# A change to a kernel

A Trainium2 kernel in Tile for eight cores. Each change is traced through the code before it is run; then its result is given, and at the end why.

## The inputs

From the reference program:

~~~python
kernel_name = 'mk_flamingo_gated_d1_seqx_r2_c3399b'
~~~

The reference program's inputs, by name, type and shape, before any split over the cores:

~~~text
x: bfloat16 [4, 1024, 1024]
ctx_2048: bfloat16 [4, 1024, 1024]
g_xattn: bfloat16 [1]
g_ffn: bfloat16 [1]
L0_xattn_Wq: bfloat16 [1024, 1024]
L0_xattn_bq: bfloat16 [1024]
L0_xattn_Wk: bfloat16 [1024, 1024]
L0_xattn_bk: bfloat16 [1024]
L0_xattn_Wv: bfloat16 [1024, 1024]
L0_xattn_bv: bfloat16 [1024]
L0_xattn_Wo: bfloat16 [1024, 1024]
L0_xattn_bo: bfloat16 [1024]
L0_ffn_w_gate: bfloat16 [1024, 64]
L0_ffn_w_shared_up: bfloat16 [1024, 512]
L0_ffn_w_shared_down: bfloat16 [256, 1024]
L0_ffn_w_up: bfloat16 [64, 1024, 256]
L0_ffn_w_down: bfloat16 [64, 128, 1024]
~~~

## The kernel

This version passes the check below. Parts that the changes do not touch are left out, as marked.

~~~python
from contextlib import ExitStack
import numpy as np
import ml_dtypes
import concourse.tile as tile
from concourse import mybir, bass
from concourse.libnrt import PhysicalAddress, get_dma_mask_from_physical, logical_to_physical_core_id
from concourse.kernels.custom_comms.operand import DstId, remote_transfer
GROUPS = [list(range(8))]
F16 = mybir.dt.float16
BF = mybir.dt.bfloat16
F32 = mybir.dt.float32
I32 = mybir.dt.int32
U32 = mybir.dt.uint32
ACT = mybir.ActivationFunctionType
ALU = mybir.AluOpType
# ... lines 16 to 26 stand in the diff
        r = arm.logical % 8
        base = arm.logical - r
        ps = arm.pa.phys
        for dst_rank, src, dst in items(r):
            pd = logical_to_physical_core_id(base + dst_rank, arm.node_id_4, trn_type="TRN2")
            pa = PhysicalAddress.from_phys(pd)
            m = get_dma_mask_from_physical(ps, pd)
            cc.remote_dma_fused([remote_transfer(dst_ids=[DstId(rid=pa.rid, pnc=pa.pnc)], dma_engine_mask=m,
                                                 remote_sem=sem.sem, src=src, dst=dst)])
def kernel(tc, ins, outs):
# ... lines 37 to 39 left out
    V, S, G, P = nc.vector, nc.scalar, nc.gpsimd, nc.tensor
    out = outs[0]
    pid = nc.partition_id()
    SQ = nc.sync
# ... lines 44 to 69 left out
    t_qm = nc.inline_tensor(qm.reshape(8, 64, 128), name="t_qm")
    t_km = nc.inline_tensor(km.reshape(9, 64, 128), name="t_km")
    fl = np.zeros((8, 2), np.float32)
    fl[4:, 0] = 1.0
    fl[:4, 1] = 1.0
    t_fl = nc.inline_tensor(fl, name="t_fl")
# ... lines 76 to 83 stand in the diff
        ps = st.enter_context(tc.psum_pool(name="ps", bufs=1))
        stg = cst.tile([128, 8192], F16, name="stg")
        big = cst.tile([128, 4 * 8192], BF, name="big")
        mine = [cst.tile([128, 8, 32], F32, name=f"mine{h}") for h in range(2)]
        RTs = [cst.tile([128, 8, 2, 16], F32, name=f"RTs{h}") for h in range(2)]
        idbf = cst.tile([128, 128], BF, name="idbf")
        SQ.dma_start(out=idbf[:], in_=t_idbf[:])
        k16 = cst.tile([128, 1560], F16, name="k16")
        id16, tri, ones, iota = k16[:, 0:128], k16[:, 128:256], k16[:, 256:384], k16[:, 384:400]
        selA = k16[:, 400:1424].rearrange("p (a l) -> p a l", a=8)
# ... lines 94 to 96 left out
        def mm():
            return ps.tile([128, 512], F32, name="pm", tag="mm", bufs=2)
        ev = [0]
        def evac(o, i):
            ev[0] += 1
            if ev[0] % 2:
                V.tensor_copy(o, i)
            else:
                S.copy(o, i)
# ... lines 106 to 111 stand in the diff
            pa = ExitStack()
            qkv = pa.enter_context(tc.sbuf_pool(name="qkv", bufs=1, reuse_waits="tile"))
            pj = pa.enter_context(tc.sbuf_pool(name="pj", bufs=1, reuse_waits="tile"))
            V2 = qkv.tile([128, 64, 128], F16, name="V2")
            Qa = qkv.tile([128, 64, 128], F16, name="Qa")
# ... lines 117 to 122 stand in the diff
            xt = [stg[:, 2048:4096].bitcast(BF).rearrange("p (b c) -> p b c", b=2), xn2[1][:].bitcast(BF)]
            cT = [stg[:, 4096 + h * 2048:6144 + h * 2048].bitcast(BF).rearrange("p (c t) -> p c t", c=8) for h in range(2)]
            xgb = [stg[:, i * 1024:(i + 1) * 1024] for i in range(2)]
            yb = [stg[:, (2 + i) * 1024:(3 + i) * 1024] for i in range(2)]
            xgTb = [stg[:, (4 + i) * 1024:(5 + i) * 1024].rearrange("p (c t) -> p c t", c=8) for i in range(2)]
            bvo = pj.tile([128, 2, 1024], BF, name="bvo")
            bvb, bob = bvo[:, 0], bvo[:, 1]
            nat = pj.tile([128, 2, 1024], F16, name="nat")
# ... lines 131 to 134 left out
            wsu = [nat[:].rearrange("p b c -> p (b c)").bitcast(BF).rearrange("p (c e) -> p c e", c=4),
                   bvo[:].rearrange("p b c -> p (b c)").rearrange("p (c e) -> p c e", c=4)]
            wsdf = stg[:, 6144:8192].bitcast(BF)
            wsd = wsdf.rearrange("p (c e) -> p c e", c=2)
            wx = [(wsu[0].rearrange("p c e -> p (c e)"), bvb), (wsdf, bob)]
            qn = pid // 4
# ... lines 141 to 157 stand in the diff
            wv = [big[:, i * 8192:(i + 1) * 8192].rearrange("p (o c m) -> p o c m", o=8, c=8) for i in range(4)]
            bqk = cst.tile([16, 128], BF, name="bqk")
            SQ.dma_start(out=bqk[0:8], in_=ins["L0_xattn_bq"][:].rearrange("(o p) -> o p", p=128))
            SQ.dma_start(out=bqk[8:16], in_=ins["L0_xattn_bk"][:].rearrange("(o p) -> o p", p=128))
            gtmp = cst.tile([128, 2], BF, name="gtmp")
            SQ.dma_start(out=gtmp[:, 0:1], in_=ins["g_xattn"][:].unsqueeze(0).to_broadcast([128, 1]))
            SQ.dma_start(out=gtmp[:, 1:2], in_=ins["g_ffn"][:].unsqueeze(0).to_broadcast([128, 1]))
            SQ.dma_start(out=bvb, in_=ins["L0_xattn_bv"][:].unsqueeze(0).to_broadcast([128, 1024]))
            SQ.dma_start(out=Ka[64:73], in_=t_km[:])
# ... lines 167 to 173 stand in the diff
            S.activation(tg[:], tg[:], ACT.Exp, scale=2.0)
# ... lines 175 to 184 stand in the diff
                for h in range(2):
                    V.bn_stats(stt[:, h], xin[:, h * 512:h * 512 + 512])
                V.bn_aggr(mv[:], stt[:])
                rs = pool.tile([128, 1], F32, name="rs", tag="rs", bufs=2)
                V.tensor_scalar(rs[:], mv[:, 1:2], 1e-5, None, op0=ALU.add)
                S.activation(rs[:], rs[:], ACT.Ln)
# ... lines 191 to 214 stand in the diff
                    for od in range(2):
                        o = dst[0:64].rearrange("p r (t h) -> p (r t) h", h=16)[:, lo:lo + n, 2 * oc + od]
                        i = pm[od * 64:od * 64 + 64, 0:n]
                        bb = bqkf[od * 64:od * 64 + 64, bi, oc:oc + 1]
                        if od:
                            S.activation(o, i, ACT.Identity, bias=bb)
                        else:
# ... lines 222 to 228 stand in the diff
                    for hf in range(2):
                        pm = mm()
                        for c in range(8):
                            P.matmul(pm[:], cT[h][:, c, b2 * 128:b2 * 128 + 128], wv[1][:, hf * 4:hf * 4 + 4, c, :], start=c == 0, stop=c == 7)
                        V.tensor_tensor(vs[:, hf * 512:hf * 512 + 512], pm[:], bvb[:, hf * 512:hf * 512 + 512], op=ALU.add)
                        yield
# ... lines 235 to 246 stand in the diff
                    g0 = h * 32 + b * 16
                    nmax = pj.tile([128, 16], F32, name="nmax", tag="nmax", bufs=2)
                    for q in range(4):
                        pm = ps.tile([128, 4, 128], F32, name="psc", tag="sc", bufs=2)
                        for j in range(4):
                            g = g0 + q * 4 + j
                            P.matmul(pm[:, j], Qa[0:72, g], Ka[0:72, g], start=True, stop=True)
                        V.tensor_reduce(nmax[:, q * 4:q * 4 + 4], pm[:], axis=AX.X, op=ALU.max, negate=True)
                        yield
                    nm16 = pj.tile([128, 16], F16, name="nm16", tag="nm16", bufs=2)
                    V.tensor_scalar(nm16[:], nmax[:], 1.0 / 64, None, op0=ALU.mult)
                    tm = ps.tile([16, 128], F16, name="tm", tag="tr", bufs=2)
                    P.transpose(tm[:], nm16[:], id16)
                    nmT = pj.tile([16, 128], F16, name="nmT", tag="nmT", bufs=2)
                    V.tensor_copy(nmT[:], tm[:])
                    SQ.dma_start(out=Qa[72:73, g0:g0 + 16, :], in_=nmT[:])
            def attn(h):
                aT = pj.tile([128, 8, 256], F16, name="aT", tag="xaT", bufs=2)
                aTs.append(aT)
                def scores(q):
                    pm = ps.tile([128, 4, 128], F32, name="psc", tag="sc", bufs=2)
                    for j in range(4):
                        g = h * 32 + q * 4 + j
                        P.matmul(pm[:, j], Ka[0:73, g], Qa[0:73, g], start=True, stop=True)
                    pt = pj.tile([128, 4, 128], F16, name="pt", tag="pt", bufs=2)
                    S.activation(pt[:], pm[:], ACT.Exp)
                    return pt
                def values(q, pt):
                    pv = ps.tile([128, 4, 128], F32, name="pv", tag="pv", bufs=2)
                    for j in range(4):
                        g = h * 32 + q * 4 + j
                        P.matmul(pv[:, j], V2[:, g], pt[:, j], start=True, stop=True)
                    rl = pj.tile([64, 512], F32, name="rl", tag="rl", bufs=2)
                    S.activation(rl[:], pv[64:128].rearrange("p j m -> p (j m)"), ACT.Ln)
                    S.activation(rl[:], rl[:], ACT.Exp, scale=-1.0)
                    for od in range(2):
                        a = pv[0:64].rearrange("p j (t h) -> p (j t) h", h=16)[:, :, od::2].rearrange("p n h -> p h n")
                        r_ = rl[:].rearrange("p (n h) -> p n h", h=16)[:, :, od::2].rearrange("p n h -> p h n")
                        V.tensor_tensor(aT[od * 64:od * 64 + 64, :, q * 32:q * 32 + 32], a, r_, op=ALU.mult)
                pt = scores(0)
                for q in range(8):
                    nx = scores(q + 1) if q < 7 else None
                    yield
                    values(q, pt)
                    pt = nx
                    yield
            def wo_ln2(h):
                aT = aTs[h]
                for b in range(2):
                    for hf in range(2):
                        pm = mm()
                        for c in range(8):
                            P.matmul(pm[:], aT[:, c, b * 128:b * 128 + 128], wv[3][:, hf * 4:hf * 4 + 4, c, :], start=c == 0, stop=c == 7)
                        sl = x2[h][:, b, hf * 512:hf * 512 + 512]
                        V.scalar_tensor_tensor(sl, pm[:], tg[:, 0:1], sl, op0=ALU.mult, op1=ALU.add)
                        yield
                    layernorm(x2[h][:, b], xn2[h][:, b], cst)
                    t1 = ps.tile([128, 8, 128], F16, name="t1", tag="tr", bufs=2)
                    for c in range(8):
                        P.transpose(t1[:, c], xn2[h][:, b, c * 128:c * 128 + 128], id16)
                    evac(xn2T[h][:, :, b * 128:b * 128 + 128], t1[:])
                    yield
            def gate(h):
                for b in range(2):
                    pg = ps.tile([128, 64], F32, name="pg", tag="sc", bufs=2)
                    for c in range(8):
                        P.matmul(pg[:], xn2T[h][:, c, b * 128:b * 128 + 128], wg[:, c], start=c == 0, stop=c == 7)
# ... lines 314 to 316 left out
                    V.tensor_scalar(s[:], s[:], 1.0, None, op0=ALU.add)
# ... lines 318 to 321 left out
                    V.tensor_reduce(sm[:], m8[:, 0:6], axis=AX.X, op=ALU.add)
# ... lines 323 to 327 left out
                    V.tensor_scalar(s[:], s[:], sm[:], 1e-30, op0=ALU.mult, op1=ALU.max)
                    for s2 in range(2):
                        V.tensor_tensor(RTs[h][:, s2 * 4:s2 * 4 + 4, b, :], s[:].rearrange("p (q e) -> p q e", q=4),
                                        rp[:].rearrange("p (q e) -> p q e", q=4), op=ALU.mult)
            qr = pid % 4
            base = [cst.tile([128, 16], F32, name=f"base{h}") for h in range(2)]
            def exchange(h):
                cc.remote_dma_broadcast_einops(mine[h][:], RTs[h][:].rearrange("p s b e -> p s (b e)"), remote_sem=sm_rt[h],
                                               rearrange="R p S f -> S p R f")
                cc.wait_inc(sm_rt[h], 16, acquire=[mine[h][:]])
                SQ.dma_start(out=xD[h][bass.ds(qr * 256, 256), :].rearrange("(p b) c -> p (b c)", b=2), in_=xn2[h][:].rearrange("p b c -> p (b c)"))
                def items(r):
                    dst = xD[h][(r % 4) * 256:(r % 4) * 256 + 256, :].rearrange("(p b) c -> p (b c)", b=2)
                    return [(r ^ k, xn2[h][:].rearrange("p b c -> p (b c)"), dst) for k in (1, 2, 3)]
                sends(tc, cc, sm_x[h], items)
                cc.wait_inc(sm_x[h], 48, acquire=[xD[h][:]])
            def swiglu(o, g, v, n):
# ... lines 345 to 350 left out
                V.tensor_tensor(e, e, g, op=ALU.mult)
                V.tensor_tensor(o, e, v, op=ALU.mult)
            def shared(h):
                hT = cst.tile([128, 2, 256], F16, name="hT", tag="hT", bufs=2)
                for k in range(2):
                    pm = mm()
                    for y in range(2):
                        for c in range(8):
                            P.matmul(pm[:, y * 256:y * 256 + 256], wsu[c // 4][:, c % 4, (y * 2 + k) * 128:(y * 2 + k) * 128 + 128], xn2T[h][:, c, :], start=c == 0, stop=c == 7)
                    swiglu(hT[:, k], pm[:, 256:512], pm[:, 0:256], 256)
                    yield
                for b in range(2):
                    for hf in range(2):
                        pm = mm()
                        for k in range(2):
                            P.matmul(pm[:], hT[:, k, b * 128:b * 128 + 128], wsd[:, k, hf * 512:hf * 512 + 512], start=k == 0, stop=k == 1)
# ... lines 367 to 372 stand in the diff
                mq = rt.tile([128, 4, 2, 16], F32, name="mq", tag="mq", bufs=1)
                mqf = mq[:].rearrange("p r b e -> p r (b e)")
                V.tensor_scalar(mqf, m3[:, 0:4], flg[:, 1:2], None, op0=ALU.mult)
                V.scalar_tensor_tensor(mqf, m3[:, 4:8], flg[:, 0:1], mqf, op0=ALU.mult, op1=ALU.add)
                mk = rt.tile([128, 4, 2, 16], F16, name="mk", tag="mk", bufs=1)
# ... lines 378 to 383 stand in the diff
                for q in range(2):
                    V.tensor_reduce(cl[:, q], pc[:, q * 8:q * 8 + 8].rearrange("p k e -> p e k"), axis=AX.X, op=ALU.add)
                if h == 0:
                    V.tensor_tensor(base[1][:], cl[:, 0], cl[:, 1], op=ALU.add)
                bs = rt.tile([128, 16], F32, name="bs", tag="bs", bufs=1)
                V.scalar_tensor_tensor(bs[:], cl[:, 0], flg[:, 0:1], base[h][:], op0=ALU.mult, op1=ALU.add)
                nq = rt.tile([128, 16], F32, name="nq", tag="nq", bufs=1)
                V.tensor_scalar(nq[:], cl[:, 0], flg[:, 1:2], None, op0=ALU.mult)
                V.scalar_tensor_tensor(nq[:], cl[:, 1], flg[:, 0:1], nq[:], op0=ALU.mult, op1=ALU.add)
                ms = rt.tile([128, 4, 16], F16, name="ms", tag="ms", bufs=1)
                V.tensor_tensor(ms[:], mk[:, :, 0], mk[:, :, 1], op=ALU.add)
                pp = ps.tile([128, 4, 16], F32, name="pp", tag="sc", bufs=2)
                P.matmul(pp[:], tri, ms[:], start=True, stop=False)
                for j in range(1, 4):
                    P.matmul(pp[:, j:4], ones, ms[:, 0:4 - j], start=False, stop=j == 3)
                pos = rt.tile([128, 4, 2, 16], F32, name="pos", tag="pos", bufs=1)
                V.tensor_copy(pos[:, :, 0], pp[:])
                V.tensor_tensor(pos[:, :, 1], pp[:], mk[:, :, 0], op=ALU.add)
                ok = rt.tile([128, 8, 16], F32, name="ok", tag="ok", bufs=1)
                w16 = rt.tile([128, 8, 16], F16, name="w16", tag="w16", bufs=1)
                posv = pos[:].rearrange("p r b e -> p (r b) e")
                V.tensor_tensor(ok[:], posv, bs[:].unsqueeze(1).to_broadcast([128, 8, 16]), op=ALU.add)
                V.scalar_tensor_tensor(w16[:].rearrange("p k e -> p (k e)"), ok[:].rearrange("p k e -> p (k e)"), CAP,
                                       mq[:].rearrange("p r b e -> p (r b e)"), op0=ALU.is_lt, op1=ALU.mult)
                p1 = rt.tile([128, 128], F32, name="p1", tag="p1", bufs=1)
                V.scalar_tensor_tensor(p1[:], pos[:].rearrange("p r b e -> p (r b e)"), 1.0, mk[:].rearrange("p r b e -> p (r b e)"),
                                       op0=ALU.add, op1=ALU.mult)
                pi = rt.tile([128, 128], I32, name="pi", tag="pi", bufs=1)
                V.tensor_scalar(pi[:], p1[:], -1.0, None, op0=ALU.add)
                ai = rt.tile([128, 128], I32, name="ai", tag="ai", bufs=1)
                bi = rt.tile([128, 128], I32, name="bi", tag="bi", bufs=1)
                V.tensor_scalar(ai[:], pi[:], 4, None, op0=ALU.arith_shift_right)
                V.tensor_scalar(bi[:], pi[:], 15, None, op0=ALU.bitwise_and)
                af = rt.tile([128, 128], F16, name="af", tag="af", bufs=1)
                bf_ = rt.tile([128, 128], F16, name="bf_", tag="bf_", bufs=1)
                V.tensor_copy(af[:], ai[:])
                V.tensor_copy(bf_[:], bi[:])
                afb = af[:].unsqueeze(1).to_broadcast([128, 16, 128])
                bfb = bf_[:].unsqueeze(1).to_broadcast([128, 16, 128])
                V.tensor_tensor(Bw, bf_[:].rearrange("p (m e) -> p m e", e=8).unsqueeze(1).to_broadcast([128, 16, 16, 8]),
                                iorep.rearrange("p a (m e) -> p a m e", e=8), op=ALU.is_equal)
# ... lines 425 to 431 stand in the diff
                        o_ = k * 16 + eg * 8
                        P.matmul(L[:], Bh[:, (k * 2 + eg) * 128:(k * 2 + eg) * 128 + 128], AV[:, :, :, o_:o_ + 8], start=k == 0, stop=k == 7)
# ... lines 434 to 441 stand in the diff
                    V.tensor_copy(f[:, :, eg * 8:eg * 8 + 8], LL[:, eg, :, 0, :])
                fo = rt.tile([128, 2, 16], F32, name="fo", tag="fo", bufs=1)
                for eg in range(2):
                    V.tensor_copy(fo[:, :, eg * 8:eg * 8 + 8], LL[:, eg, :, 1, :])
# ... lines 446 to 450 left out
                for d in (1, 2, 4, 8):
                    V.tensor_copy(cs[:, 1 - cur, 0:d], cs[:, cur, 0:d])
                    V.tensor_tensor(cs[:, 1 - cur, d:16], cs[:, cur, d:16], cs[:, cur, 0:16 - d], op=ALU.add)
                    cur = 1 - cur
                exn = rt.tile([128, NX], F32, name="exn", tag="exn", bufs=1)
                for xi in range(NX):
                    mx = rt.tile([128, 16], F32, name="mx", tag="mx", bufs=2)
                    V.scalar_tensor_tensor(mx[:], cs[:, cur], float(xi + 1), xe[:], op0=ALU.is_equal, op1=ALU.mult)
                    t_ = rt.tile([128, 3, 16], F32, name="t_", tag="t_", bufs=2)
                    V.tensor_tensor(t_[:, 0:2], fo[:], mx[:].unsqueeze(1).to_broadcast([128, 2, 16]), op=ALU.mult)
                    V.tensor_tensor(t_[:, 2], mx[:], iota, op=ALU.mult)
                    r3 = rt.tile([128, 3], F32, name="r3", tag="r3", bufs=2)
                    V.tensor_reduce(r3[:], t_[:], axis=AX.X, op=ALU.add)
                    V.tensor_copy(f[:, :, 16 + xi], r3[:, 0:2])
                    V.tensor_copy(exn[:, xi:xi + 1], r3[:, 2:3])
                exi = rt.tile([128, NX], I32, name="exi", tag="exi", bufs=2)
                V.tensor_copy(exi[:], exn[:])
                gi = rt.tile([128, NT], U32, name="gi", tag="gi", bufs=2)
                V.tensor_scalar(gi[:], f[:, 0], -1.0, 0.0, op0=ALU.add, op1=ALU.max)
                si = rt.tile([128, NT], U32, name="si", tag="si", bufs=2)
# ... lines 471 to 495 stand in the diff
                    xgT = xgTb[n % 2]
                    V.tensor_copy(xgT, tp[:])
                    pu = mm()
                    for y in range(2):
                        for c in range(8):
                            P.matmul(pu[:, y * 128:y * 128 + 128], wu[:, c, y * 128:y * 128 + 128], xgT[:, c], start=c == 0, stop=c == 7)
                    hh = rt.tile([128, 128], F16, name="hh", tag="hh", bufs=2)
                    swiglu(hh[:], pu[:, 0:128], pu[:, 128:256], 128)
                    return hh, wd
                def back(n, hh, wd):
                    t = tiles[n]
                    y = yb[n % 2]
                    for hf in range(2):
# ... lines 509 to 515 stand in the diff
                prev = None
                for n in range(N):
                    cur = front(n)
                    if n + 2 < N:
                        gather(n + 2)
                    yield
                    if prev:
                        back(n - 1, *prev)
                        yield
                    prev = cur
                back(N - 1, *prev)
# ... lines 527 to 549 stand in the diff
                    cc.wait_inc(sm_o[h], 16 * 4 + 8 * 4, acquire=[rec[h][:]])
                    of = out[:].rearrange("n t c -> (n t) c")
                    for r in range(8):
                        SQ.dma_start(out=of[h * 2048 + r * 256:h * 2048 + r * 256 + 256], in_=rec[h][r])
            SQ.dma_start(out=kf[:], in_=t_cf[:])
            flg = cst.tile([128, 2], F32, name="flg")
            wg = cst.tile([128, 8, 64], BF, name="wg")
            V.memset(base[0][:], 0.0)
            scrA = big[:, 0:8192].bitcast(F16)
            AV = scrA[:, 0:4096].rearrange("p (v a m) -> p v a m", v=2, a=16)
# ... lines 560 to 565 stand in the diff
                    e, o = i + 9 * k, k * 4096
                    WU[e] = (V2f if i < 2 else Qaf)[:, o + (i % 2) * 2048:o + (i % 2) * 2048 + 2048]
                    WD[e] = Kaf[:, o + i * 1024:o + i * 1024 + 1024]
            for i in range(5):
                WU[4 + i] = big[:, 8192 + i * 3072:8192 + i * 3072 + 2048]
                WD[4 + i] = big[:, 8192 + i * 3072 + 2048:8192 + i * 3072 + 3072]
            for i in range(3):
                WU[13 + i] = big[:, 24576 + i * 3072:24576 + i * 3072 + 2048]
                WD[13 + i] = big[:, 24576 + i * 3072 + 2048:24576 + i * 3072 + 3072] if i < 2 else big[:, 23552:24576]
            WU = [w.rearrange("p (c m) -> p c m", c=8) for w in WU]
            def loadw(lo, hi):
                for e in range(lo, hi):
                    SQ.dma_start(out=WU[e], in_=ins["L0_ffn_w_up"][e].rearrange("(c p) m -> p c m", p=128))
                    SQ.dma_start(out=WD[e], in_=ins["L0_ffn_w_down"][e])
            def run(*gs):
                for g in gs:
                    for _ in g:
                        pass
# ... lines 584 to 604 stand in the diff
            SQ.dma_start(out=scrA[:, 6144:8192], in_=t_io[:])
            loadw(0, 9)
# ... lines 607 to 616 stand in the diff
                take(m0, 1)
# ... lines 618 to 636 stand in the diff
~~~

## The check

Each version is built for the chip and then run in the instruction-level simulator with its race detector on. The run must end, and the outputs must be finite and agree with the reference within bounds. A version can fail by a data race, a semaphore race, a deadlock, NaN or inf, wrong values, a read of memory that it has not written, or a refusal by the build. The simulator fills memory that was never written with NaN and refuses most reads of bytes that still belong to an earlier tile. Tile gives a tile its slot at its first write; tiles of one tag take their slots in the order in which the code first writes them, while other ready work may be reordered; a deadlock over slots is found when the kernel is built. The race detector takes semaphore waits and drains, with what follows from them, as order. Queue order serves between TensorE's matmuls and transposes, except in the row-tile case below; on another engine it does not order a compute instruction's write after an earlier compute instruction's read, whatever the distance. It also counts as data races, when nothing orders them, two engines on one PSUM bank and 32-partition quadrant, reads included; two matmuls from different row tiles of one tiling mode into one bank and quadrant; and two Pool instructions in which different Q7 cores both read or both write the same 16 partitions, the cores being counted from each operand's start partition. A wait on an engine's compute instruction covers its earlier compute instructions. Most reads of SBUF or PSUM bytes last written under another tensor's name are refused, padding included.

## Change 1, to the kernel above

~~~diff
--- before.py
+++ after.py
@@ -16,11 +16,12 @@
 AX = mybir.AxisListType
 CAP = 512.0
 NX = 2
+NA = (1, 2)
 def input_shard_spec():
     s = (None, ("core_b", "hbm"), None)
     w = (("core_a", "core_b", "hbm"), None)
     e = (("core_b", "hbm"), None, None)
-    return {"x": s, "ctx_2048": s, "L0_xattn_Wq": w, "L0_xattn_Wk": w, "L0_xattn_Wv": w, "L0_xattn_Wo": w,
+    return {"x": s, "ctx_2048": s, "L0_xattn_Wq": w, "L0_xattn_Wv": w, "L0_xattn_Wo": w,
             "L0_ffn_w_up": e, "L0_ffn_w_down": e}
 def sends(tc, cc, sem, items):
     for arm in tc.SwitchCoreId([mybir.EngineType.Pool], n=128):
@@ -76,8 +77,8 @@
     vd = nc.dram_tensor("vd", [512, 1024], F16)
     rec = [nc.dram_tensor(f"rec{h}", [8, 256, 1024], BF) for h in range(2)]
     xD = [nc.dram_tensor(f"xD{h}", [1024, 1024], F16) for h in range(2)]
-    partD = [nc.dram_tensor(f"partD{h}", [3, 128, 2048], F16) for h in range(2)]
-    acc = [nc.dram_tensor(f"acc{h}", [1024 + 128, 1024], F16) for h in range(2)]
+    partD = [nc.dram_tensor(f"partD{h}", [3 * NA[h], 128, 2048], F16) for h in range(2)]
+    acc = [[nc.dram_tensor(f"acc{h}{a}", [1024 + 128, 1024], F16) for a in range(NA[h])] for h in range(2)]
     st = ExitStack()
     with st:
         cst = st.enter_context(tc.sbuf_pool(name="cst", bufs=1))
@@ -106,6 +107,7 @@
         rt = st.enter_context(tc.sbuf_pool(name="rt", bufs=1))
         x2 = [cst.tile([128, 2, 1024], F32, name=f"x2{h}") for h in range(2)]
         xn2T = [cst.tile([128, 8, 256], F16, name=f"xn2T{h}") for h in range(2)]
+        st.enter_context(tc.manual_schedule(engines={mybir.EngineType.PE, mybir.EngineType.Pool}))
         with tc.collective(replica_groups=GROUPS, shared_outs=[big[:]] + [m[:] for m in mine] + [t[:] for t in partD] +
                            [t[:] for t in xD] + [t[:] for t in rec], sems=16) as cc:
             sm_w, sm_rt, sm_x, sm_p, sm_o = cc.sems[0:4], cc.sems[4:6], cc.sems[6:8], cc.sems[8:10], cc.sems[10:12]
@@ -117,6 +119,7 @@
             Ka = qkv.tile([128, 64, 128], F16, name="Ka")
             V2f, Qaf, Kaf = [t[:].rearrange("p r m -> p (r m)").bitcast(BF) for t in (V2, Qa, Ka)]
             wns = [Qaf[:, i * 1024:(i + 1) * 1024] for i in range(4)]
+            wkn = [V2f[:, i * 1024:(i + 1) * 1024] for i in range(8)]
             wown = [Qaf[:, (4 + i) * 1024:(5 + i) * 1024] for i in range(4)]
             xn2 = [pj.tile([128, 2, 1024], F16, name=f"xn2{h}") for h in range(2)]
             ct = [stg[:, 0:2048].bitcast(BF).rearrange("p (b c) -> p b c", b=2), xn2[0][:].bitcast(BF)]
@@ -141,17 +144,23 @@
             def load_in(t, name, h):
                 SQ.dma_start(out=t, in_=ins[name][bass.ds(qn + 2 * h, 1)].rearrange("n (p b) c -> p (n b) c", b=2))
             names = ("L0_xattn_Wk", "L0_xattn_Wv", "L0_xattn_Wq", "L0_xattn_Wo")
-            SQ.dma_start(out=wns[0], in_=ins[names[0]][:])
+            SQ.dma_start(out=wkn[0], in_=ins[names[0]][0:128])
             load_in(ct[0], "ctx_2048", 0)
-            for i in range(1, 4):
-                SQ.dma_start(out=wns[i], in_=ins[names[i]][:])
+            SQ.dma_start(out=wns[1], in_=ins[names[1]][:])
+            for i in range(1, 8):
+                SQ.dma_start(out=wkn[i], in_=ins[names[0]][i * 128:i * 128 + 128])
+                if i == 3:
+                    SQ.dma_start(out=wns[2], in_=ins[names[2]][:])
             load_in(xt[0], "x", 0)
+            SQ.dma_start(out=wns[3], in_=ins[names[3]][:])
             SQ.dma_start(out=k16[:], in_=t_c16[:])
-            for i in range(4):
+            def wtr(dst, src, eng=None):
                 tt = ps.tile([128, 8, 128], BF, name="tt", tag="tr", bufs=2)
                 for c in range(8):
-                    P.transpose(tt[:, c], wns[i][:, c * 128:c * 128 + 128], idbf[:])
-                V.tensor_copy(wown[i], tt[:].rearrange("p c o -> p (c o)"))
+                    P.transpose(tt[:, c], src[:, c * 128:c * 128 + 128], idbf[:])
+                (evac if eng is None else V.tensor_copy)(dst, tt[:].rearrange("p c o -> p (c o)"))
+            def wshare(i):
+                wtr(wown[i], wns[i], V)
                 dst = big[:, i * 8192:(i + 1) * 8192].rearrange("p (r f) -> p r f", r=8)
                 cc.remote_dma_broadcast_einops(dst, wown[i], remote_sem=sm_w[i], repeat="R p f -> S p R f")
                 cc.wait_inc(sm_w[i], 16, acquire=[dst])
@@ -167,7 +176,6 @@
             for i in range(2):
                 SQ.dma_start(out=Qa[64:72, i * 32:i * 32 + 32], in_=t_qm[:, i * 32:i * 32 + 32])
             SQ.dma_start(out=bob, in_=ins["L0_xattn_bo"][:].unsqueeze(0).to_broadcast([128, 1024]))
-            G.memset(V2[:, :, 64:128], 1.0)
             tg = cst.tile([128, 2], F32, name="tg")
             S.preload_act_table_set("natural_log_exp_and_others")
             V.tensor_scalar(tg[:], gtmp[:], 40.0, None, op0=ALU.min)
@@ -175,10 +183,11 @@
             V.tensor_scalar(tg[:], tg[:], 1.0, None, op0=ALU.add)
             V.reciprocal(tg[:], tg[:])
             V.tensor_scalar(tg[:], tg[:], -2.0, 1.0, op0=ALU.mult, op1=ALU.add)
-            bp = ps.tile([128, 16], BF, name="bp", tag="tr", bufs=2)
-            P.transpose(bp[:], bqk[:], idbf[0:16, 0:16])
             bqkf = cst.tile([128, 2, 8], F32, name="bqkf")
-            V.tensor_copy(bqkf[:].rearrange("p a o -> p (a o)"), bp[:])
+            def bias_t():
+                bp = ps.tile([128, 16], BF, name="bp", tag="tr", bufs=2)
+                P.transpose(bp[:], bqk[:], idbf[0:16, 0:16])
+                V.tensor_copy(bqkf[:].rearrange("p a o -> p (a o)"), bp[:])
             def layernorm(xin, xout, pool):
                 stt = pool.tile([128, 2, 6], F32, name="stt", tag="stt", bufs=2)
                 mv = pool.tile([128, 2], F32, name="mv", tag="mv", bufs=2)
@@ -191,24 +200,28 @@
                 S.activation(rs[:], rs[:], ACT.Exp, scale=-0.5)
                 V.tensor_scalar(xout, xin, mv[:, 0:1], rs[:], op0=ALU.subtract, op1=ALU.mult)
             xT = [None, None]
-            def prep(h):
+            def prep_c(h):
                 for b in range(2):
                     t2 = ps.tile([128, 8, 128], BF, name="t2", tag="tr", bufs=2)
                     for c in range(8):
                         P.transpose(t2[:, c], ct[h][:, b, c * 128:c * 128 + 128], idbf[:])
                     evac(cT[h][:, :, b * 128:b * 128 + 128], t2[:])
+            def prep_x(h):
                 xT[h] = pj.tile([128, 8, 256], F16, name="xTh", tag="xaT", bufs=2)
                 for b in range(2):
                     xn = natb()
                     layernorm(xt[h][:, b], xn, pj)
+                    yield
                     t1 = ps.tile([128, 8, 128], F16, name="t1", tag="tr", bufs=2)
                     for c in range(8):
                         P.transpose(t1[:, c], xn[:, c * 128:c * 128 + 128], id16)
                     evac(xT[h][:, :, b * 128:b * 128 + 128], t1[:])
                 for b in range(2):
                     V.scalar_tensor_tensor(x2[h][:, b], bob, tg[:, 0:1], xt[h][:, b], op0=ALU.mult, op1=ALU.add)
-            def proj_qk(dst, W, src, bi, lo, n):
+            def proj_qk(dst, W, src, bi, lo, n, pre=None):
                 for oc in range(8):
+                    if pre:
+                        pre(oc)
                     pm = mm()
                     for c in range(8):
                         P.matmul(pm[:, 0:n], W[:, oc, c], src[:, c], start=c == 0, stop=c == 7)
@@ -222,7 +235,12 @@
                             V.tensor_scalar(o, i, bb, None, op0=ALU.add)
                     yield
             def proj(h):
-                yield from proj_qk(Ka, wv[0], cT[h], 1, h * 256, 256)
+                yield from proj_k(h)
+                yield from proj_v(h)
+                yield from proj_q(h)
+            def proj_k(h, pre=None):
+                yield from proj_qk(Ka, wv[0], cT[h], 1, h * 256, 256, pre)
+            def proj_v(h):
                 for b2 in range(2):
                     b = 2 * h + b2
                     vs = natb()
@@ -235,12 +253,14 @@
                     SQ.dma_start(out=vd[b * 128:b * 128 + 128, :], in_=vs)
                     SQ.dma_start(out=V2[:, b * 16:b * 16 + 16, 0:64],
                                  in_=vd[b * 128:b * 128 + 128, :].rearrange("n (g d) -> (n g) d", d=64).rearrange("(r p) d -> p r d", p=128))
+            def proj_q(h):
                 yield from proj_qk(Qa, wv[2], xT[h][:], 0, h * 256, 256)
             def zero(h):
                 zt = pj.tile([128, 512], F16, name="zt", tag="zt", bufs=1)
                 V.tensor_scalar(zt[:], nat[:, 0, 0:512], 1e9, None, op0=ALU.is_gt)
-                for i in range(9):
-                    SQ.dma_start(out=acc[h][i * 128:i * 128 + 128, :].rearrange("p (a c) -> p a c", a=2), in_=zt[:].unsqueeze(1).to_broadcast([128, 2, 512]))
+                for a in acc[h]:
+                    for i in range(9):
+                        SQ.dma_start(out=a[i * 128:i * 128 + 128, :].rearrange("p (a c) -> p a c", a=2), in_=zt[:].unsqueeze(1).to_broadcast([128, 2, 512]))
             aTs = []
             def attn_max(h):
                 for b in range(2):
@@ -367,6 +387,7 @@
                         sl = x2[h][:, b, hf * 512:hf * 512 + 512]
                         V.scalar_tensor_tensor(sl, pm[:], tg[:, 1:2], sl, op0=ALU.mult, op1=ALU.add)
                         yield
+            RR = [None, None]
             def route(h):
                 T = {}
                 m3 = mine[h][:]
@@ -378,6 +399,7 @@
                 V.tensor_scalar(mk[:], mq[:], 0.0, None, op0=ALU.is_gt)
                 ma = rt.tile([128, 8, 2, 16], F16, name="ma", tag="ma", bufs=1)
                 V.tensor_scalar(ma[:].rearrange("p r b e -> p r (b e)"), m3, 0.0, None, op0=ALU.is_gt)
+                yield
                 pc = ps.tile([128, 16, 16], F32, name="pc", tag="sc", bufs=2)
                 P.matmul(pc[:].rearrange("p k e -> p (k e)"), ones, ma[:].rearrange("p r b e -> p (r b e)"), start=True, stop=True)
                 cl = rt.tile([128, 2, 16], F32, name="cl", tag="cl", bufs=1)
@@ -425,7 +447,9 @@
                 V.tensor_tensor(AV[:, 1], afb, iorep, op=ALU.is_equal)
                 V.tensor_tensor(AV[:, 0], AV[:, 1], tkr.unsqueeze(1).to_broadcast([128, 16, 128]), op=ALU.mult)
                 V.tensor_tensor(AV[:, 1], AV[:, 1], w16[:].rearrange("p k e -> p (k e)").unsqueeze(1).to_broadcast([128, 16, 128]), op=ALU.mult)
+                yield
                 LL = ps.tile([128, 2, 2, 2, 8], F32, name="LL", tag="sc", bufs=2)
+                Lms = []
                 for eg in range(2):
                     L = ps.tile([128, 2, 16, 8], F32, name="L", tag="pv", bufs=2)
                     for k in range(8):
@@ -434,8 +458,12 @@
                     Lm = rt.tile([128, 2, 16, 8], F16, name="Lm", tag="Lm", bufs=2)
                     V.tensor_tensor(Lm[:].rearrange("p v a e -> p (v a) e"), L[:].rearrange("p v a e -> p (v a) e"),
                                     diag.unsqueeze(1).to_broadcast([128, 32, 8]), op=ALU.mult)
+                    Lms.append(Lm)
+                yield
+                for eg in range(2):
                     for a in range(8):
-                        P.matmul(LL[:, eg].rearrange("p v h e -> p (v h) e"), selA[:, a], Lm[:, :, a::8, :].rearrange("p v h e -> p (v h) e"), start=a == 0, stop=a == 7)
+                        P.matmul(LL[:, eg].rearrange("p v h e -> p (v h) e"), selA[:, a], Lms[eg][:, :, a::8, :].rearrange("p v h e -> p (v h) e"), start=a == 0, stop=a == 7)
+                yield
                 NT = 16 + NX
                 f = rt.tile([128, 2, NT], F32, name="f", tag="f", bufs=2)
                 for eg in range(2):
@@ -471,25 +499,27 @@
                 z_ = rt.tile([128, NT], F32, name="z_", tag="z_", bufs=1)
                 V.tensor_scalar(z_[:], f[:, 0], 0.0, kf[:, 0:1], op0=ALU.is_equal, op1=ALU.mult)
                 V.scalar_tensor_tensor(si[:], f[:, 0], -1.0, z_[:], op0=ALU.add, op1=ALU.add)
-                return gi, si, f, exi
-            def moe(h, R):
-                gi, si, f, exi = R
+                RR[h] = (gi, si, f, exi)
+            def moe(h):
+                gi, si, f, exi = RR[h]
                 tiles = list(range(16)) + [16 + i for i in range(NX)]
                 N = len(tiles)
                 def gather(n):
                     t = tiles[n]
                     G.indirect_dma_start(out=xgb[n % 2], out_offset=None, in_=xD[h][:], in_offset=bass.IndirectOffsetOnAxis(ap=gi[:, t:t + 1], axis=0))
+                def extra(xi):
+                    ev_ = SQ.value_load(exi[0:1, xi:xi + 1], min_val=0, max_val=15)
+                    SQ.dma_start(out=wx[xi][0].rearrange("p (c m) -> p c m", c=8), in_=ins["L0_ffn_w_up"][bass.ds(ev_, 1)].rearrange("n (c p) m -> p (n c) m", p=128))
+                    SQ.dma_start(out=wx[xi][1], in_=ins["L0_ffn_w_down"][bass.ds(ev_, 1)].rearrange("n p m -> p (n m)"))
                 def front(n):
                     t = tiles[n]
+                    if n == (13, 1)[h]:
+                        for xi in range(NX):
+                            extra(xi)
                     if t < 16:
                         wu, wd = WU[t], WD[t]
                     else:
-                        xi = t - 16
-                        ev_ = SQ.value_load(exi[0:1, xi:xi + 1], min_val=0, max_val=15)
-                        wu = wx[xi][0].rearrange("p (c m) -> p c m", c=8)
-                        wd = wx[xi][1]
-                        SQ.dma_start(out=wu, in_=ins["L0_ffn_w_up"][bass.ds(ev_, 1)].rearrange("n (c p) m -> p (n c) m", p=128))
-                        SQ.dma_start(out=wd, in_=ins["L0_ffn_w_down"][bass.ds(ev_, 1)].rearrange("n p m -> p (n m)"))
+                        wu, wd = wx[t - 16][0].rearrange("p (c m) -> p c m", c=8), wx[t - 16][1]
                     tp = ps.tile([128, 8, 128], F16, name="tp", tag="tr", bufs=2)
                     for c in range(8):
                         P.transpose(tp[:, c], xgb[n % 2][:, c * 128:c * 128 + 128], id16)
@@ -509,7 +539,7 @@
                         pd = ps.tile([128, 512], F32, name="pd", tag="pv", bufs=2)
                         P.matmul(pd[:], hh[:], wd[:, hf * 512:hf * 512 + 512], start=True, stop=True)
                         S.activation(y[:, hf * 512:hf * 512 + 512], pd[:], ACT.Copy, scale=f[:, 1, t:t + 1])
-                    G.indirect_dma_start(out=acc[h][:], out_offset=bass.IndirectOffsetOnAxis(ap=si[:, t:t + 1], axis=0),
+                    G.indirect_dma_start(out=acc[h][n % NA[h]][:], out_offset=bass.IndirectOffsetOnAxis(ap=si[:, t:t + 1], axis=0),
                                          in_=y, in_offset=None, compute_op=ALU.add)
                 gather(0)
                 gather(1)
@@ -527,23 +557,35 @@
                 yield
             own = lambda: aTs[0][:].rearrange("p c t -> p (c t)")
             def ret_send(h):
+                rows = lambda a, lo: acc[h][a][lo, :].rearrange("(p b) c -> p (b c)", b=2)
                 def items(r):
                     o = []
-                    for k in (1, 2, 3):
-                        d = (r ^ k) % 4
-                        o.append((r ^ k, acc[h][d * 256:d * 256 + 256, :].rearrange("(p b) c -> p (b c)", b=2), partD[h][k - 1]))
+                    for a in range(NA[h]):
+                        for k in (1, 2, 3):
+                            d = (r ^ k) % 4
+                            o.append((r ^ k, rows(a, slice(d * 256, d * 256 + 256)), partD[h][a * 3 + k - 1]))
                     return o
+                for a in range(NA[h]):
+                    SQ.dma_start(out=prts(h)[a], in_=rows(a, bass.ds(qr * 256, 256)))
                 sends(tc, cc, sm_p[h], items)
-                SQ.dma_start(out=own(), in_=acc[h][bass.ds(qr * 256, 256), :].rearrange("(p b) c -> p (b c)", b=2))
+            def prts(h):
+                fl = lambda t: t.rearrange("p c t -> p (c t)")
+                o = [fl(aTs[0][:]), fl(xn2[0][:]), fl(aTs[1][:])]
+                if h == 0:
+                    return o[:2] + [o[2], o[1]]
+                return o + [stg[:, i * 2048:i * 2048 + 2048] for i in range(3)] + [V2[:, i * 16:i * 16 + 16].rearrange("p a b -> p (a b)") for i in range(2)]
             def ret_add(h):
-                prts = [xn2[0][:].rearrange("p c t -> p (c t)"), aTs[1][:].rearrange("p c t -> p (c t)")]
-                cc.wait_inc(sm_p[h], 16 * 3, acquire=[partD[h][:]])
-                for i in range(3):
-                    t = prts[i % 2]
-                    SQ.dma_start(out=t, in_=partD[h][i])
-                    V.tensor_tensor(own(), own(), t, op=ALU.add)
+                own, bufs = prts(h)[0], prts(h)
+                cc.wait_inc(sm_p[h], 16 * 3 * NA[h], acquire=[partD[h][:]])
+                for i in range(3 * NA[h]):
+                    SQ.dma_start(out=bufs[NA[h] + i], in_=partD[h][i]) if h else None
+                for i in range(1, 4 * NA[h]):
+                    t = bufs[i]
+                    if h == 0:
+                        SQ.dma_start(out=t, in_=partD[h][i - 1])
+                    V.tensor_tensor(own, own, t, op=ALU.add)
                 ob = xn2[1][:].rearrange("p c t -> p (c t)").bitcast(BF)
-                V.scalar_tensor_tensor(ob, own(), tg[:, 1:2], x2[h][:].rearrange("p b c -> p (b c)"), op0=ALU.mult, op1=ALU.add)
+                V.scalar_tensor_tensor(ob, own, tg[:, 1:2], x2[h][:].rearrange("p b c -> p (b c)"), op0=ALU.mult, op1=ALU.add)
                 sends(tc, cc, sm_o[h], lambda r: [(0, ob, rec[h][r].rearrange("(p b) c -> p (b c)", b=2))])
             def final(h):
                 with tc.If(pid == 0):
@@ -560,6 +602,13 @@
             Bh = scrA[:, 4096:6144]
             Bw = Bh.rearrange("p (m b e) -> p b m e", b=16, e=8)
             iorep = scrA[:, 6144:8192].rearrange("p (a m) -> p a m", a=16)
+            def run(*gs):
+                for g in gs:
+                    for _ in g:
+                        pass
+            def take(g, n):
+                for _ in range(n):
+                    next(g, None)
             WU, WD = [None] * 16, [None] * 16
             for k in range(2):
                 for i in range(4):
@@ -584,21 +633,47 @@
             def take(g, n):
                 for _ in range(n):
                     next(g, None)
-            prep(0)
+            prep_c(0)
+            wtr(big[:, 0:1024], wkn[0])
+            wshare(1)
             load_in(ct[1], "ctx_2048", 1)
+            bias_t()
+            wsh = {2: 2, 4: 3}
+            def pre(oc):
+                if oc:
+                    wtr(big[:, oc * 1024:oc * 1024 + 1024], wkn[oc])
+                if oc in wsh:
+                    wshare(wsh[oc])
+            run(proj_k(0, pre))
+            for i in range(4):
+                G.memset(V2[:, i * 16:i * 16 + 16, 64:128], 1.0)
             load_in(xt[1], "x", 1)
-            run(proj(0))
-            prep(1)
+            for _ in prep_x(0):
+                pass
+            run(proj_v(0))
+            prep_c(1)
+            run(proj_q(0))
             zero(0)
             zero(1)
             SQ.dma_start(out=flg[:], in_=t_fl[bass.ds(pid, 1), :].to_broadcast([128, 2]))
             SQ.dma_start(out=wg[:], in_=ins["L0_ffn_w_gate"][:].rearrange("(c p) e -> p c e", p=128))
-            p1 = proj(1)
-            for _ in attn_max(0):
+            pk, px = proj_k(1), prep_x(1)
+            for i, _ in enumerate(attn_max(0)):
+                if i % 2:
+                    take(pk, 1)
+                if i in (4, 6):
+                    take(px, 1)
+            run(px)
+            def rest():
+                yield from pk
+                yield from proj_v(1)
+                yield from proj_q(1)
+            p1 = rest()
+            for i, _ in enumerate(attn(0)):
+                if i % 2:
+                    take(p1, 1)
+            for i, _ in enumerate(wo_ln2(0)):
                 take(p1, 1)
-            for _ in attn(0):
-                pass
-            run(wo_ln2(0))
             gate(0)
             exchange(0)
             run(p1)
@@ -607,10 +682,18 @@
             for c in range(2):
                 SQ.dma_start(out=wsu[c], in_=ins["L0_ffn_w_shared_up"][c * 512:c * 512 + 512].rearrange("(c p) e -> p c e", p=128))
             SQ.dma_start(out=wsd, in_=ins["L0_ffn_w_shared_down"][:].rearrange("(c p) e -> p c e", p=128))
+            r0 = route(0)
             run(attn_max(1))
-            R0 = route(0)
-            m0 = moe(0, R0)
-            for _ in attn(1):
+            take(r0, 2)
+            a1 = attn(1)
+            take(a1, 8)
+            take(r0, 1)
+            take(a1, 1)
+            take(r0, 1)
+            take(a1, 2)
+            run(r0)
+            m0 = moe(0)
+            for _ in a1:
                 take(m0, 1)
             loadw(9, 13)
             for _ in wo_ln2(1):
@@ -618,19 +701,27 @@
             gate(1)
             exchange(1)
             loadw(13, 16)
+            for h in range(2):
+                for _ in shared(h):
+                    take(m0, 1)
+            r1 = route(1)
+            take(r1, 2)
             take(m0, 4)
-            run(shared(0))
-            take(m0, 4)
-            run(shared(1))
-            R1 = route(1)
+            take(r1, 1)
+            take(m0, 1)
+            take(r1, 1)
+            take(m0, 2)
+            run(r1)
             run(m0)
+            m1 = moe(1)
+            take(m1, 2)
             ret_send(0)
-            m1 = moe(1, R1)
-            take(m1, 10)
+            take(m1, 8)
             ret_add(0)
+            take(m1, 8)
+            final(0)
             run(m1)
             ret_send(1)
-            final(0)
             ret_add(1)
             final(1)
             pa.close()
~~~

### Trace

1. The diff in order:
- `NA = (1, 2)`; `L0_xattn_Wk` leaves the shard spec, so each core holds all 1024 rows of it.
- `partD` becomes `[3 * NA[h], 128, 2048]`; `acc[h]` becomes a list of `NA[h]` DRAM tensors.
- `manual_schedule` for PE and Pool.
- `wkn`: eight views of `V2f`, 1024 bf16 columns each.
- Weight loads: `wkn[0..7]` and `wns[1..3]`; `wns[0]` is no longer loaded.
- The transpose-and-broadcast loop becomes `wtr` and `wshare`, called later. PSUM tag `tr`, semaphores `sm_w[1..3]`.
- The `V2` memset moves and is split in four; `bias_t` is called later.
- `prep` splits into `prep_c` and `prep_x`; `proj` splits in three; `zero` loops over `acc[h]`.
- `route` becomes a generator that fills `RR`; the `Lm` multiplies are parted from the `selA` matmuls.
- `moe` loads the extra experts earlier, and scatters alternate over `NA[h]` accumulators.
- `ret_send`, `prts` and `ret_add` change the return path, waiting for `16 * 3 * NA[h]`.
- The driver at the end is interleaved anew.

2. Local Wk. `wtr(big[:, 0:1024], wkn[0])` writes chunk 0, and `pre(oc)` writes chunk oc for oc 1 to 7. `wv[0]` reads `W[:, oc, c]`, which is `big[:, oc*1024 + c*128 ...]`. `tt[:, c]` holds the transpose of rows oc*128.. against input columns c*128... The layouts agree: trip 0 uses chunk 0 written just above, trip 4 uses columns 4096:5120, trip 7 ends at 8192. `pre` precedes the matmuls of its trip. This closes.

3. `wkn` fills all 8192 columns of `V2`. The old memset of `V2[:, :, 64:128]` would have spoiled it before the transposes. The memset now follows `run(proj_k(0, pre))`, whose last trip reads `wkn[7]`. `proj_v(0)`, which writes `V2[..., 0:64]`, comes later. The move is sound for `V2`. The question it raises: does any other buffer hold raw weights past a write that stayed behind?

4. `wns = [Qaf[:, i * 1024:(i + 1) * 1024] ...]` and `wown = [Qaf[:, (4 + i) * 1024:(5 + i) * 1024] ...]` are views of `Qa`. The statement that stayed is `SQ.dma_start(out=Qa[64:72, i * 32:i * 32 + 32], in_=t_qm[...])`, for i = 0 and 1. It covers partitions 64 to 71 over all 64 groups, so all 8192 columns there.

Before the change, the loop body with `P.transpose(tt[:, c], wns[i]...)`, `V.tensor_copy(wown[i], ...)` and the broadcast ran as plain code above that DMA. Now that body is only defined there. The first call, `wshare(1)`, stands after `prep_c(0)` near the end of the function, and `wshare(2)` and `wshare(3)` run from `pre` at oc = 2 and 4.

5. Does anything put the mask load behind `wshare`? Tile derives dependencies from the order in which instructions are traced. The trace order is: load `wns[1..3]`, write the mask, read `wns[1..3]`, write `wown[1..3]`. The mask DMA therefore waits for the weight loads (write after write), and the transposes wait for the mask. Everything is ordered, so this is no race, but the data is wrong. All printed lines sit at the same indentation, and no later statement reloads `t_qm` into `Qa[64:72]`.

6. Extent of the damage:
- Rows 64 to 71 of `wns[1]` (Wv, columns 1024:2048), `wns[2]` (Wq) and `wns[3]` (Wo) are mask halves read as bf16. After the transpose, output channels 64 to 71 of each core's shard are wrong, and all eight cores broadcast them.
- `wown[1..3]` at columns 5120:8192 overwrite the mask rows for groups 40 to 63 on partitions 64 to 71. `scores` of half 1 reads `Qa[0:73, g]` for g = 32 to 63, so 24 of its 32 groups get transposed weight bits for mask rows.
- `proj_q` writes only `dst[0:64]` and `attn_max` only `Qa[72:73]`, so nothing mends partitions 64 to 71.

7. Does this stay finite? The values of `qm` and `km` are in lines left out. The scores go to `ACT.Exp` with no scale, and the maximum is stored as `1.0 / 64` of itself in fp16, which points to a large product of masks.
- A large `qm` seen as bf16 is far larger still: fp16 32 is 0x5000, which in bf16 is about 8.6e9. V and Q channels of that size overflow the fp16 `vs` and `Qa` to inf.
- If instead `qm` is 1 and `km` is large, the lost mask rows hold bf16 weights read as fp16. A weight near 0.03 is 0x3D00, about 1.25, so scores reach the order of 1e5. Then `nm16` is above 1000, where fp16 steps are 1, and 64 × 0.5 leaves an error up to 32 in the exponent. `exp(32)` overflows the fp16 `pt`. In `values`, the matmul reads that inf, ahead of `Ln` and `Exp`.
- Only small masks would stay finite, with wrong values.

8. Remaining places, briefly.
- `sm_p[h]`: three sends per accumulator, 16 each, so 48 for half 0 and 96 for half 1, equal to `16 * 3 * NA[h]`.
- Half 1's index into `bufs` runs to 2 + 5 = 7, and `prts(1)` has 3 + 3 + 2 = 8 entries. Half 0 has four entries, the fourth repeating `o[1]`.
- `extra` runs at n = 13 for half 0, after the `shared` calls have read `wsu` and `wsd`: the driver takes 1 + 8 + 2 steps of `a1` before `m0`, and the `shared` loops come before the last takes. Whether the count of `m0` steps reaches n = 13 earlier matters: `a1` has 16 steps, so about 5 remain, plus `wo_ln2`'s 6 and the 12 of `shared` at about two steps per tile. That is about 23 steps, so n is near 12 when `shared` ends. Tile orders the accesses, but the margin is one tile.
- Alternating scatters write different tensors, and `ret_add` sums both. This closes.

9. Ranking. The overwritten weight rows and mask rows are certain on every schedule, because the traced order itself is wrong. They reach V, Q, Wo and the scores of half 1 before any later fault could. No race, deadlock or build refusal was found ahead of it. Given the size the masks probably have, overflow in fp16 leading to inf or NaN is the likelier first sign; finite wrong values are the alternative if the masks are small.

Verdict before the run: it produces NaN or inf (chance of passing: 4 in 100).

### Result

The version produced NaN or inf.

~~~text
concourse.bass_interp.WorkerFailure: Worker process crashed during simulation: 1 (exit code 1), 2 (exit code 1), 3 (exit code 1), 4 (exit code 1), 5 (exit code 1), 6 (exit code 1), 7 (exit code 1), 8 (exit code 1)
Worker 1 raised bass_rust.NonfiniteError: nat_141 has 8192 nonfinite elements, 6.25%
(The other workers' errors are in this exception's `raised`, and on stderr.)
~~~

## Trying a fix

Steps 4 to 6 found this fault. 8192 elements at 6.25% make a 128 by 1024 `nat` buffer with 64 bad columns: output channels 64 to 71 of eight cores' Wv shards, for 128 tokens. The `t_qm` load must be traced after `wshare(3)` and before `attn_max(0)`.

~~~diff
--- before.py
+++ after.py
@@ -174,6 +174,4 @@
             SQ.dma_start(out=bvb, in_=ins["L0_xattn_bv"][:].unsqueeze(0).to_broadcast([128, 1024]))
             SQ.dma_start(out=Ka[64:73], in_=t_km[:])
-            for i in range(2):
-                SQ.dma_start(out=Qa[64:72, i * 32:i * 32 + 32], in_=t_qm[:, i * 32:i * 32 + 32])
             SQ.dma_start(out=bob, in_=ins["L0_xattn_bo"][:].unsqueeze(0).to_broadcast([128, 1024]))
             tg = cst.tile([128, 2], F32, name="tg")
@@ -646,4 +644,6 @@
                     wshare(wsh[oc])
             run(proj_k(0, pre))
+            for i in range(2):
+                SQ.dma_start(out=Qa[64:72, i * 32:i * 32 + 32], in_=t_qm[:, i * 32:i * 32 + 32])
             for i in range(4):
                 G.memset(V2[:, i * 16:i * 16 + 16, 64:128], 1.0)
~~~

All three `wshare` calls now read `wns` and send `wown` before the masks are written, and the first reader of rows 64 to 71 as masks, `attn_max(0)`, comes later. Tile makes the DMA wait for the sends' reads. No tile or count changes. The load of the extra experts is first traced at step 26 of `m0`, against 23 steps taken when `shared` ends. The remaining risk is a later fault in the new return path or interleaving. Chance of passing: 80 in 100.

The patched version passed the check.

The pass confirms that moving the `t_qm` load below `run(proj_k(0, pre))` cures the fault. It gives up only the early issue of two small loads and keeps the whole change. The printed lines show no second place to mend. The pass does not show which values the left-out `qm` holds, and reading the message as one `natb()` buffer rests on a left-out definition. The patched version was not run on a chip.

## Why change 1 failed

The rule comes from the code: a view written before it is read loses its bytes, and Tile takes dependencies from the traced order, so it keeps a wrong order faithfully. Before the change the transposes and the broadcast stood above the mask load, and that placement alone protected the weights.

On a chip the same ordered writes would destroy the same weights, so the harm is real and not the checker's alone (not run).

The trace in hindsight. Steps 4 to 6 decided it and hold. The first branch of step 7 fits a first failure at V, before any score; both branches rested on the left-out `qm` and `km`.

Step 8 has two false statements. "Alternating scatters write different tensors" is false for half 0: `NA` is `(1, 2)`, so `n % 1` always picks one accumulator. "the margin is one tile" is also false: `front(n)` runs at take 2n from n = 1 on, so 23 takes reach `front(11)`, two tiles short of `front(13)`. Neither touches the verdict, and the patched version showed no second fault.

To carry over. When a block that reads or writes a buffer is turned into a function called later, check every read and write left behind that reaches the same bytes through another view, here `Qa` under `wns` and `wown`.
